# A change to a kernel

A Trainium2 kernel in raw Bass. Each change is traced through the code before it is run; then its result is given, and at the end why.

## The inputs

From the reference program:

~~~python
kernel_name = 'mk_prb_d1_jaxref_r4_43d43f'
_drawn_inputs = setup_inputs
def setup_inputs(seed: int=0):
    np.random.seed(seed)
    _w = jnp.asarray
    def _L0_attn_setup():
        import jax, jax.numpy as jnp
        import numpy as np
        DIM = 256
        B, S = (4, 1024)
        key = jax.random.key(seed)
        ks = jax.random.split(key, 7)
        s = 1.0 / np.sqrt(DIM)
        return {'x': jax.random.normal(ks[0], (B, S, DIM), dtype=jnp.float32), 'wq': jax.random.uniform(ks[1], (DIM, DIM), minval=-s, maxval=s, dtype=jnp.float32), 'bq': jax.random.uniform(ks[2], (DIM,), minval=-s, maxval=s, dtype=jnp.float32), 'wk': jax.random.uniform(ks[3], (DIM, DIM), minval=-s, maxval=s, dtype=jnp.float32), 'bk': jax.random.uniform(ks[4], (DIM,), minval=-s, maxval=s, dtype=jnp.float32), 'wv': jax.random.uniform(ks[5], (DIM, DIM), minval=-s, maxval=s, dtype=jnp.float32), 'bv': jax.random.uniform(ks[6], (DIM,), minval=-s, maxval=s, dtype=jnp.float32)}
    _L0_attn_in = _L0_attn_setup()
    def _L0_ffn_setup():
        import jax, jax.numpy as jnp
        import numpy as np
        ALPHA = 1.0
        key = jax.random.key(seed)
        ks = jax.random.split(key, 7)
        B, S, IN, OUT = (8, 2048, 256, 256)
        RANK, DDIM, UDIM = (4, 100, 50)
        return {'hidden_states': jax.random.normal(ks[0], (B, S, IN), dtype=jnp.float32), 'W': jax.random.normal(ks[1], (OUT, IN), dtype=jnp.float32) * 0.02, 'b': jax.random.normal(ks[2], (OUT,), dtype=jnp.float32) * 0.02, 'lora_down': jax.random.normal(ks[3], (RANK, DDIM), dtype=jnp.float32) * 0.1, 'lora_up': jax.random.normal(ks[4], (UDIM, RANK), dtype=jnp.float32) * 0.1, 'down_aux': jax.random.normal(ks[5], (DDIM, IN), dtype=jnp.float32) * 0.03, 'up_aux': jax.random.normal(ks[6], (OUT, UDIM), dtype=jnp.float32) * 0.03}
    _L0_ffn_in = _L0_ffn_setup()
    _d = {'L0_attn_x': _L0_attn_in['x'], 'L0_attn_wq': _L0_attn_in['wq'], 'L0_attn_bq': _L0_attn_in['bq'], 'L0_attn_wk': _L0_attn_in['wk'], 'L0_attn_bk': _L0_attn_in['bk'], 'L0_attn_wv': _L0_attn_in['wv'], 'L0_attn_bv': _L0_attn_in['bv'], 'L0_ffn_W': _L0_ffn_in['W'], 'L0_ffn_b': _L0_ffn_in['b'], 'L0_ffn_lora_down': _L0_ffn_in['lora_down'], 'L0_ffn_lora_up': _L0_ffn_in['lora_up'], 'L0_ffn_down_aux': _L0_ffn_in['down_aux'], 'L0_ffn_up_aux': _L0_ffn_in['up_aux']}
    _x0 = _d['L0_attn_x']
    _d['L0_attn_x'] = jax.random.normal(jax.random.fold_in(jax.random.key(seed), 1), (8, 1024, 256), dtype=_x0.dtype)
    del _x0
    return _d
def setup_inputs(seed=0):
    import zlib
    import numpy as np
    out = dict(_drawn_inputs(seed))
    spreads = {}
    factors = {'L0_attn_wq': 4.408,
     'L0_attn_bq': 8.0,
     'L0_attn_wk': 4.331,
     'L0_attn_bk': 64.0,
     'L0_ffn_b': 2.923,
     'L0_ffn_lora_down': 2.965,
     'L0_ffn_lora_up': 3.319,
     'L0_ffn_down_aux': 3.093,
     'L0_ffn_up_aux': 3.071,
     'L0_attn_bv': 3.235}
    for name, (base, spread) in spreads.items():
        noise = np.random.default_rng([zlib.crc32(name.encode()), seed]).standard_normal(out[name].shape)
        drawn = base * np.exp(spread * noise) if base else spread * noise
        out[name] = jnp.asarray(drawn.astype(out[name].dtype))
    for name, factor in factors.items():
        out[name] = (out[name] * factor).astype(out[name].dtype)
    return out
~~~

## The kernel

This version passes the check below. Parts that the changes do not touch are left out, as marked.

~~~python
import concourse.bass as bass
from concourse import mybir
from contextlib import ExitStack
def attention_plus_lora_ffn(
    nc: bass.Bass,
    x: bass.AP,
    x_t_in: bass.AP,
    wq: bass.AP,
    wk: bass.AP,
    wv_t: bass.AP,
    bv: bass.AP,
    ffn_w_t: bass.AP,
# ... lines 13 to 17 left out
):
# ... lines 19 to 22 left out
    AXIS = mybir.AxisListType.X
    B, S, D = x.shape
    PT = 128
    BANK = 512
    TILES = S // PT
    DT = D // PT
# ... lines 29 to 31 left out
    RAW = 2
    HELD = TILES - RAW
    ORDER = (4, 5, 6, 7, 2, 3, 0, 1)
    PAIRS = TILES // 2
    ONES = 2
    LINE = 512
    V_ROW = D + 32
    BLOCK = 32
    QUADS = PT // BLOCK
    RANK = 4
    DDIM = down_aux.shape[0]
    UDIM = up_aux_t_in.shape[0]
    SMALL = small_in.shape[1]
    SCALE = float(D) ** -0.5
    EPS = 1e-5
    DMA = 16
# ... lines 48 to 55 left out
    def rows(w):
        return w.rearrange("(t p) n -> p t n", p=PT)
# ... lines 58 to 60 left out
    with ctx:
# ... lines 62 to 67 left out
        def sem(name):
            return ctx.enter_context(nc.semaphore(name))
# ... lines 70 to 72 left out
        lora_down_t = small[0:DDIM, 2 * DT:2 * DT + RANK]
        lora_up_t = small[0:RANK, 2 * DT + RANK:2 * DT + RANK + UDIM]
        bias_all = sb("bias_all", [PT, D])
        identity = sb("identity", [PT, PT])
# ... lines 77 to 81 left out
        vf_hi = operand("vf_hi", [PT, DT, 2 * D])
        vf_lo = operand("vf_lo", [PT, DT, 2 * D])
        e_row = sb("e_row", [PT, D])[:, :]
# ... lines 85 to 89 left out
        xn = x_t[:, :, :].rearrange("p t (n d) -> p (t n) d", d=D)
        prod = sb("prod", [PT, TILES, D])
        stat_rows = prod[:, :, :].rearrange("p (s n) d -> p s (n d)", s=2)
        base = [sb(f"base{i}", [PT, TILES, D]) for i in range(2)]
# ... lines 94 to 101 left out
        e_row_sum = sb("e_row_sum", [PT, 1])
# ... lines 103 to 110 left out
        v_hi = [operand(f"v_hi{i}", [PT, TILES, V_ROW]) for i in range(2)]
        v_lo = [operand(f"v_lo{i}", [PT, TILES, D]) for i in range(2)]
# ... lines 113 to 122 left out
        wk_sb, wq_sb, wv_t_sb, ffn_t_sb = (s[:, i, :].rearrange("p (t n) -> p t n", t=DT) for i in range(4))
        early = base[1]
        bv_all, ffn_b_all = (early[:, i, :] for i in range(2))
        up_aux_t = early[0:UDIM, 2, :]
        bq_wide = early[:, 3, :].rearrange("p (t n) -> p t n", t=DT)
        down_aux_sb = early[0:DDIM, 4, :]
        low_rank = early[0:RANK, 6, :]
        mid_rank = early[0:UDIM, 7, :]
        s_ps = [bank(f"s_ps{i}") for i in range(4)]
        o_ps = [bank(f"o_ps{i}") for i in range(2)]
        g_ps = [bank(f"g_ps{i}") for i in range(2)]
        x0_loaded = [sem(f"x0_loaded{j}") for j in range(4)]
        x_loaded = [sem(f"x_loaded{i}") for i in range(2)]
        x_t_loaded = sem("x_t_loaded")
        wk_loaded = sem("wk_loaded")
        wq_loaded = sem("wq_loaded")
        small_loaded = sem("small_loaded")
        lora_loaded = sem("lora_loaded")
# ... lines 141 to 147 left out
        identity_made = sem("identity_made")
        bq_spread = sem("bq_spread")
        bias_made = sem("bias_made")
        a_mm = sem("a_mm")
        e_row_mm = sem("e_row_mm")
        b_parts_mm = sem("b_parts_mm")
        low_rank_mm = sem("low_rank_mm")
        mid_rank_mm = sem("mid_rank_mm")
# ... lines 156 to 158 left out
        e_row_made = sem("e_row_made")
        b_parts_made = sem("b_parts_made")
        wv_hi_made = sem("wv_hi_made")
        wv_lo_made = sem("wv_lo_made")
        low_rank_made = sem("low_rank_made")
        mid_rank_made = sem("mid_rank_made")
        ffn_summed = sem("ffn_summed")
        ffn_hi_made = sem("ffn_hi_made")
        ffn_lo_made = sem("ffn_lo_made")
# ... lines 168 to 172 left out
        shift_rstd_made = sem("shift_rstd_made")
        xn_made = sem("xn_made")
# ... lines 175 to 181 stand in the diff
        e_shift_made = sem("e_shift_made")
        e_raw_made = sem("e_raw_made")
# ... lines 184 to 195 left out
        first_v_lo_made = sem("first_v_lo_made")
        first_z_mm = sem("first_z_mm")
# ... lines 198 to 203 stand in the diff
        v_lo_made = sem("v_lo_made")
        group_done = sem("group_done")
# ... lines 206 to 215 left out
        shifted = sem("shifted")
# ... lines 217 to 231 left out
        def pair(ap):
            return ap.rearrange("p (m n) -> p m n", m=2)
        TURN_BANKS = (g_ps[0], g_ps[1], g_ps[1], s_ps[3])
# ... lines 235 to 241 stand in the diff
            return len(STAGES) + b
# ... lines 243 to 249 stand in the diff
        def score_bank(n):
            return (s_ps + g_ps + s_ps[0:RAW])[n]
        def sum_bank(b, t):
            if TILES * b + t < TILES * B - QT:
                return o_ps[t % 2]
            return (s_ps[0:2] + o_ps)[t % QT]
        def p_pair(g, parts, j):
            if g < LAST:
                return parts[:, ORDER[2 * j]:ORDER[2 * j] + 2, :]
            places = (xt_hi, xt_lo) if parts is p_hi_sb else (v_lo, v_hi)
            flat = places[j // 2][B % 2][:, :, :].rearrange("p t n -> p (t n)")
            return flat[:, j % 2 * 2 * Q:(j % 2 + 1) * 2 * Q].rearrange("p (t q) -> p t q", t=2)
        def s_pair(j):
            return s[:, ORDER[2 * j]:ORDER[2 * j] + 2, :]
# ... lines 264 to 274 stand in the diff
            for turn in range(c):
                for place in range(4):
                    count += len(groups_at(b, turn, place))
# ... lines 278 to 280 left out
        def _(sp):
            def load_first(j):
                n = TILES // 4
                sp.dma_start(x_sb[0][:, j * n:(j + 1) * n, :],
# ... lines 285 to 297 stand in the diff
                if b > 1:
                    if b - 2 < EARLY:
                        sp.wait_ge(xn_made, PAIRS)
                        sp.wait_ge(first_xn_made, PAIRS)
                    else:
                        sp.wait_ge(stats_made, TILES * (b - 1))
                        sp.wait_ge(prod_made, prods(b - 2))
                    sp.wait_ge(x_bias_made, b - 1)
                sp.dma_start(x_sb[b % 2][:, :, :], x_v[b, :, :].rearrange("p (n d) -> p n d", d=D))\
                  .then_inc(x_loaded[b % 2], DMA)
            def load_t(b):
# ... lines 309 to 315 stand in the diff
            def store(b, c):
                sp.wait_ge(out_made, TILES * b + QT * (c + 1))
                t = slice(QT * c, QT * (c + 1))
                sp.dma_start(out_v[b, :, t, :], base[b % 2][:, t, :]).then_inc(stored[c], DMA)
# ... lines 320 to 329 left out
            for t in range(TILES - QT, TILES):
                sp.wait_ge(out_made, TILES * (B - 1) + t + 1)
                sp.dma_start(out_v[B - 1, :, t, :], base[(B - 1) % 2][:, t, :]).then_inc(last_stored[t % QT], DMA)
            for c in range(CHUNKS):
                sp.wait_ge(stored[c], DMA * (B - (c == CHUNKS - 1)))
            for tile_stored in last_stored:
                sp.wait_ge(tile_stored, DMA)
        @block.gpsimd
        def _(pool):
# ... lines 339 to 343 left out
            nc.gpsimd.affine_select(out=identity[:, :], in_=identity[:, :], compare_op=ALU.not_equal, fill=1.0,
                                    base=0, pattern=[[-1, PT]], channel_multiplier=1).then_inc(identity_made, 1)
# ... lines 346 to 348 left out
            def make_rstd(b, stage=0):
# ... lines 350 to 391 left out
            def make_e_raw(b):
                pool.wait_ge(e_sum_made, TILES * (b + 1))
                pool.wait_ge(e_row_sum_made, 1)
                wait(pool, e_made, b if b > EARLY else 0)
                nc.gpsimd.tensor_tensor(e_scaled[:, :], e_sum[:, :], rstd[b % 2], ALU.mult).then_inc(e_scaled_made, 1)
                nc.gpsimd.tensor_tensor(e_shift[:, :], shift_rstd[b % 2][:, :], e_row_sum[:, :].to_broadcast([PT, TILES]),
                                        ALU.mult).then_inc(e_shift_made, 1)
                pool.wait_ge(e_scaled_made, b - EARLY + 1)
                pool.wait_ge(e_shift_made, b - EARLY + 1)
                nc.gpsimd.tensor_tensor(e_raw[:, :], e_scaled[:, :], e_shift[:, :], ALU.add).then_inc(e_raw_made, 1)
            def norm_x_t(b, h):
                n = 2 * (b - EARLY) + h + 1
                if h == 0:
                    pool.wait_ge(x_t_loaded, DMA * (b - EARLY + 1))
                    pool.wait_ge(stat_rows_made, 2 * (b - EARLY + 1))
                for row, op, made in ((0, ALU.add, mean_off), (1, ALU.mult, x_t_normed)):
                    if row == 1:
                        pool.wait_ge(mean_off, n)
                    nc.gpsimd.tensor_tensor(x_t[:, :, half(h)], x_t[:, :, half(h)],
                                            stat_rows[:, row, half(h)].unsqueeze(1).to_broadcast([PT, DT, S // 2]),
                                            op).then_inc(made, 1)
            def make_xt_lo(b, h):
                pool.wait_ge(xt_hi_made, 2 * (b - EARLY) + h + 1)
                nc.gpsimd.tensor_tensor(xt_lo[b % 2][:, :, half(h)], x_t[:, :, half(h)],
                                        xt_hi[b % 2][:, :, half(h)].bitcast(f32), ALU.subtract)\
                  .then_inc(xt_lo_made, 1)
            def make_p_lo(g, pairs=PAIRS):
                for j in range(pairs):
                    pool.wait_ge(p_hi_made, PAIRS * g + j + 1)
                    nc.gpsimd.tensor_tensor(p_pair(g, p_lo_sb, j), s_pair(j), p_pair(g, p_hi_sb, j).bitcast(f32),
                                            ALU.subtract).then_inc(p_lo_made, 1)
            def shift_raw(g):
                pool.wait_ge(raw_made, RAW * (g + 1))
                pool.wait_ge(top_made, g + 1)
                wait(pool, p_lo_made, PAIRS * g)
                nc.gpsimd.tensor_tensor(s[:, 0:RAW, :], raw[:, :, :],
                                        top[:, :].unsqueeze(1).to_broadcast([PT, RAW, Q]), ALU.subtract)\
                  .then_inc(raw_shifted, 1)
# ... lines 430 to 460 stand in the diff
                shift_raw(CHUNKS * (b + 1))
                if b + 2 < B:
                    norm_x_t(b + 2, 1)
                    make_xt_lo(b + 2, 0)
                    if b + 3 < B:
                        make_rstd(b + 3)
                    make_xt_lo(b + 2, 1)
# ... lines 468 to 475 stand in the diff
                                     scale=rstd[0][:, n:n + 1]).then_inc(xn_made, 1)
            def turned_hi(j):
                act.wait_ge(turned_mm, j + 1)
                nc.scalar.activation(xt_hi[0][:, :, pair_of_columns(j)], two(TURN_BANKS[j][:, :]), ACT.Copy)\
                  .then_inc(turned_hi_made, 1)
            def first_v_hi(j):
                act.wait_ge(first_v_mm, j + 1)
                nc.scalar.activation(v_hi[0][:, 2 * j:2 * j + 2, 0:D], pair(FIRST_V_BANKS[j][:, :]), ACT.Copy)\
                  .then_inc(first_v_hi_made, 1)
# ... lines 485 to 489 left out
            def make_group_hi(b, k):
# ... lines 491 to 494 left out
                else:
                    nc.scalar.activation(v_hi[b % 2][:, k - NT, 0:D], ps[:, 0:D], ACT.Copy).then_inc(group_hi_made, 1)
            def make_groups_hi(b, c, place):
                for k in groups_at(b, c, place):
# ... lines 499 to 508 stand in the diff
                act.wait_ge(e_sum_made, TILES * (b + 1))
                if b >= EARLY:
# ... lines 511 to 522 left out
            def make_xt_hi(b, h):
                act.wait_ge(x_t_normed, 2 * (b - EARLY) + h + 1)
                if h == 0:
                    wait(act, score_mm, TILES * CHUNKS * (b - 1))
                    wait(act, group_mm, groups(b - 2, NG - 1) if b > 2 else 0)
                nc.scalar.activation(xt_hi[b % 2][:, :, half(h)], x_t[:, :, half(h)], ACT.Copy)\
                  .then_inc(xt_hi_made, 1)
            def make_raw(g, n):
                act.wait_ge(tile_max_made, TILES * g + n + 1)
                wait(act, raw_shifted, g)
                nc.scalar.activation(raw[:, n, :], score_bank(n)[:, :], ACT.Copy).then_inc(raw_made, 1)
            def make_p(g, i):
                n = ORDER[i]
                b = g // CHUNKS
                if i < HELD:
                    act.wait_ge(shifted, HELD * g + i + 1)
# ... lines 539 to 541 left out
            def make_p_hi(g, j):
                act.wait_ge(p_made, TILES * g + 2 * j + 2)
# ... lines 544 to 556 stand in the diff
            act.wait_ge(a_mm, 1)
# ... lines 558 to 598 stand in the diff
                if g > 0:
                    make_p_hi(g, 0)
                    make_raw(g + 1, 0)
                    make_p_hi(g, 1)
                    make_groups_hi(b, c, 0)
# ... lines 604 to 610 stand in the diff
                if g + 1 == LAST:
                    make_p_hi(LAST, 0)
                make_groups_hi(b, c, 1)
                make_p(g + 1, 2)
# ... lines 615 to 621 stand in the diff
                for i in range(5, TILES):
                    make_p(g + 1, i)
                if later:
                    make_xt_hi(b + 2, 1)
                make_groups_hi(b, c, 3)
                if c == 0 and b + 1 < B:
                    make_e_sum(b + 1, range(TILES))
                    make_e(b + 1)
        @block.vector
        def _(dve):
            dve.wait_ge(small_loaded, DMA)
# ... lines 633 to 635 left out
            def make_stats(b, tiles):
                wait(dve, mean_var_made, TILES * b)
                for n in tiles:
                    nc.vector.bn_stats(stats[:, n, :], x_sb[b % 2][:, n, :]).then_inc(stats_made, 1)
            def make_mean_var(b, tiles=range(TILES)):
                dve.wait_ge(stats_made, TILES * b + tiles.stop)
                wait(dve, shift_rstd_made, rstd_count(b - 1) if b else 0)
                for n in tiles:
                    nc.vector.bn_aggr(mean_var[:, n, :], stats[:, n, :]).then_inc(mean_var_made, 1)
            def make_first_xn(n):
# ... lines 646 to 657 stand in the diff
                nc.vector.tensor_tensor(xt_lo[0][:, :, columns], two(TURN_BANKS[j][:, :]),
                                        xt_hi[0][:, :, columns].bitcast(f32), ALU.subtract).then_inc(turned_lo_made, 1)
            def first_v_lo(j):
                dve.wait_ge(first_v_hi_made, j + 1)
                tiles = slice(2 * j, 2 * j + 2)
                nc.vector.tensor_tensor(v_lo[0][:, tiles, :], pair(FIRST_V_BANKS[j][:, :]),
                                        v_hi[0][:, tiles, 0:D].bitcast(f32), ALU.subtract).then_inc(first_v_lo_made, 1)
            def make_z_lo(ps, h, d):
                return nc.vector.scalar_tensor_tensor(zt_lo[:, d, half(h)], ps[:, :], z_bias[:, d:d + 1],
                                                      zt_hi[:, d, half(h)].bitcast(f32), ALU.add, ALU.subtract)
            def first_z_lo(k):
# ... lines 669 to 680 stand in the diff
                if k < NT:
                    make_z_lo(ps, *HALVES[k]).then_inc(group_done, 1)
                else:
                    n = k - NT
                    nc.vector.tensor_tensor(v_lo[b % 2][:, n, :], ps[:, 0:D], v_hi[b % 2][:, n, 0:D].bitcast(f32),
                                            ALU.subtract).then_inc(v_lo_made, 1)
                    if n == 0:
                        dve.wait_ge(x_bias_made, b + 1)
# ... lines 689 to 693 left out
            def make_stat_row(b, i):
                dve.wait_ge(stat_cols_made, QUADS * QUADS * (b - EARLY + 1))
                dve.wait_ge(e_sum_made, TILES * b)
                nc.vector.transpose(stat_rows[:, i, :], stat_cols[:, i, :, :].rearrange("p n r -> p (n r)")
                                    .unsqueeze(2).to_broadcast([PT, S // BLOCK, BLOCK])).then_inc(stat_rows_made, 1)
            def make_tile_max(g, n):
                b = g // CHUNKS
                dve.wait_ge(score_mm, TILES * g + n + 1)
                if n == 0:
                    dve.wait_ge(e_made, b + 1)
                    wait(dve, shifted, HELD * g)
                    wait(dve, raw_shifted, g)
                    nc.vector.tensor_scalar(tile_max[:, :], score_bank(n)[:, :], e[b % 2][:, 0:1], None, ALU.add)\
                      .then_inc(tile_max_made, 1)
                else:
                    dve.wait_ge(tile_max_made, TILES * g + n)
                    nc.vector.scalar_tensor_tensor(tile_max[:, :], score_bank(n)[:, :], e[b % 2][:, n:n + 1],
                                                   tile_max[:, :], ALU.add, ALU.max).then_inc(tile_max_made, 1)
# ... lines 712 to 737 left out
            def shift(g, i):
                n = ORDER[i]
                if i == 0:
                    dve.wait_ge(top_made, g + 1)
                if i % 2 == 0:
                    wait(dve, p_lo_made, PAIRS * (g - 1) + i // 2 + 1 if g else 0)
                nc.vector.tensor_tensor(s[:, n, :], score_bank(n)[:, :], top[:, :], ALU.subtract).then_inc(shifted, 1)
            def make_last_p(j):
                if j == 1:
                    dve.wait_ge(p_hi_made, PAIRS * LAST + 2)
# ... lines 748 to 751 left out
                nc.vector.tensor_tensor(p_pair(LAST, p_lo_sb, j), s_pair(j), p_pair(LAST, p_hi_sb, j).bitcast(f32),
                                        ALU.subtract).then_inc(last_p_lo_made, 1)
            def make_out(b, t):
# ... lines 755 to 759 left out
                nc.vector.scalar_tensor_tensor(base[b % 2][:, t, :], o[:, 0:D], p_sum_inv[:, i:i + 1],
                                               base[b % 2][:, t, :], ALU.mult, ALU.add).then_inc(out_made, 1)
            for j in range(2):
# ... lines 763 to 783 stand in the diff
                                           a_hi[:, :, :].rearrange("p t n -> p (t n)").bitcast(f32),
                                           ALU.mult, ALU.subtract).then_inc(a_lo_made, 1)
            first_v_lo(0)
            first_v_lo(1)
# ... lines 788 to 857 stand in the diff
                make_max_col(g + 1)
                spread_max_col(g + 1)
# ... lines 860 to 862 left out
                shift(g + 1, 0)
                shift(g + 1, 1)
                if g + 1 == LAST:
                    shift(g + 1, 2)
                    make_out(b, c * QT + 1)
                    for i in range(3, HELD):
                        shift(g + 1, i)
                else:
                    make_out(b, c * QT)
                    for i in range(2, HELD):
# ... lines 873 to 878 stand in the diff
                make_out(b, c * QT + 2)
                if c == 1 and b + 3 < B:
                    make_stats(b + 3, range(TILES // 2, TILES))
                    make_mean_var(b + 3)
                if g + 1 == LAST:
                    make_last_p(1)
                    make_out(b, c * QT + 3)
# ... lines 886 to 891 stand in the diff
        def _(pe):
            def split_products(ps, left_hi, left_lo, right_hi, right_lo):
                for d in range(DT):
                    nc.tensor.matmul(ps, left_hi(d), right_hi(d), start=(d == 0), stop=False)
                    nc.tensor.matmul(ps, left_hi(d), right_lo(d), start=False, stop=False)
                    mm = nc.tensor.matmul(ps, left_lo(d), right_hi(d), start=False, stop=(d == DT - 1))
                return mm
            def turn(j):
                pe.wait_ge(xn_made, j + 1)
                pe.wait_ge(first_xn_made, j + 1)
# ... lines 902 to 909 stand in the diff
                                                 xn[:, 2 * j + m, d * PT:(d + 1) * PT], identity[:, :])
                mm.then_inc(turned_mm, 1)
            def first_tokens(ps, j, right):
                for m in range(2):
                    t = slice((2 * j + m) * PT, (2 * j + m + 1) * PT)
                    mm = split_products(ps[:, m * D:(m + 1) * D], lambda d: xt_hi[0][:, d, t], lambda d: xt_lo[0][:, d, t],
                                        lambda d: vf_hi[:, d, right], lambda d: vf_lo[:, d, right])
                return mm
            def first_v(j):
# ... lines 919 to 936 stand in the diff
                return split_products(ps[:, :], lambda d: a_hi[:, d, o], lambda d: a_lo[:, d, o],
                                      lambda d: xt_hi[i][:, d, half(h)], lambda d: xt_lo[i][:, d, half(h)])
            def first_z(k):
# ... lines 940 to 942 left out
                pe.wait_ge(turned_lo_made, PAIRS // 2 * (h + 1))
# ... lines 944 to 948 left out
            def group(b, k, shifts=0):
# ... lines 950 to 954 left out
                if k < NT:
                    h, d = HALVES[k]
                    pe.wait_ge(xt_lo_made, 2 * (b - EARLY) + h + 1)
                    mm = z(ps, i, h, d)
                else:
                    n = k - NT
                    t = slice(n * PT, (n + 1) * PT)
                    mm = split_products(ps[:, :], lambda d: xt_hi[i][:, d, t], lambda d: xt_lo[i][:, d, t],
# ... lines 963 to 967 left out
            def scores(g, n):
# ... lines 969 to 976 left out
                if n < 4:
                    wait(pe, shifted, HELD * (g - 1) + 3 + n if g else 0)
                    if g == 0 and n == 3:
                        pe.wait_ge(turned_lo_made, PAIRS)
# ... lines 981 to 992 left out
            def add_pair(g, u, j):
# ... lines 994 to 997 left out
                for m in range(2):
                    n = ORDER[2 * j + m]
# ... lines 1000 to 1007 stand in the diff
                if b == 0 and c == 0 and u == 0:
                    pe.wait_ge(ones_made, 2)
                    pe.wait_ge(first_v_lo_made, PAIRS)
                    pe.wait_ge(first_ffn_added, PAIRS)
                elif c == 0 and u == 0:
# ... lines 1013 to 1015 left out
                for j in range(PAIRS):
                    if u == 0:
                        pe.wait_ge(p_lo_made, PAIRS * g + j + 1)
                    mm = add_pair(g, u, j)
                mm.then_inc(pv_mm, 1)
            def last_p_times_v():
                for j in range(PAIRS // 2):
                    for u in range(QT):
                        if j == 0 and u == 0:
                            pe.wait_ge(p_lo_made, PAIRS * LAST + 1)
                            pe.wait_ge(shifted, HELD * LAST + 4)
                        if j == 0 and u >= 2:
                            pe.wait_ge(out_made, TILES * B - QT + u - 3)
# ... lines 1029 to 1031 left out
                for u in range(QT):
                    for j in range(PAIRS // 2, PAIRS):
                        if u == 0:
# ... lines 1035 to 1056 stand in the diff
                    mm = nc.tensor.matmul(o_ps[1][:, d:d + 1], wq_sb[:, o, d * PT:(d + 1) * PT],
                                          bk_col[:, o:o + 1], start=(o == 0), stop=(o == DT - 1))
            mm.then_inc(b_parts_mm, 1)
            def make_a(d):
                for o in range(DT):
                    mm = nc.tensor.matmul(s_ps[2][:, d * D:(d + 1) * D], wk_sb[:, o, d * PT:(d + 1) * PT], wq_sb[:, o, :],
# ... lines 1063 to 1079 stand in the diff
            mm.then_inc(delta_mm, 1)
            scores(0, 0)
# ... lines 1082 to 1133 left out
~~~

## The check

Each version is built for the chip and then run in the instruction-level simulator with its race detector on. The run must end, and the outputs must be finite and agree with the reference within bounds. A version can fail by a data race, a semaphore race, a deadlock, NaN or inf, wrong values, a read of memory that it has not written, or a refusal by the build. The simulator fills memory that was never written with NaN and refuses most reads of bytes that still belong to an earlier tile.

## Change 1, to the kernel above

~~~diff
--- before.py
+++ after.py
@@ -175,7 +175,6 @@
         first_xn_made = sem("first_xn_made")
         x_bias_made = sem("x_bias_made")
         prod_made = sem("prod_made")
-        late_prod_made = sem("late_prod_made")
         e_sum_made = sem("e_sum_made")
         e_row_sum_made = sem("e_row_sum_made")
         e_scaled_made = sem("e_scaled_made")
@@ -198,6 +197,7 @@
         first_z_hi_made = sem("first_z_hi_made")
         first_z_lo_made = sem("first_z_lo_made")
         first_ffn_mm = sem("first_ffn_mm")
+        first_ffn_copied = sem("first_ffn_copied")
         first_ffn_added = sem("first_ffn_added")
         group_mm = sem("group_mm")
         group_hi_made = sem("group_hi_made")
@@ -235,7 +235,8 @@
         FIRST_V_BANKS = (o_ps[0], g_ps[0], o_ps[0], o_ps[0])
         FIRST_Z_BANKS = (s_ps[0], s_ps[1], o_ps[0], o_ps[1])
         FIRST_FFN_BANKS = (o_ps[0], o_ps[1], o_ps[0], o_ps[1])
-        POOL_PRODS = 2
+        RANK_BANK = s_ps[3]
+        WARM = 24
         def group_bank(k):
             return g_ps[k % 2]
         def rstd_count(b):
@@ -243,7 +244,7 @@
         def stage_of(tile):
             return [first <= tile < end for first, end in STAGES].index(True)
         def prods(b):
-            return PAIRS * b + POOL_PRODS
+            return PAIRS * (b + 1)
         def pair_of_columns(j):
             return slice(2 * j * PT, (2 * j + 2) * PT)
         LAST = CHUNKS * B - 1
@@ -264,11 +265,12 @@
         def groups(b, k):
             return NG * (b - 1) + k + 1
         V_GROUPS = {0: (4, 5), 1: (6, 7), 2: (8, 9), 3: (10, 11)}
+        FIRST_PLACES = [{2: (0, 1), 3: (2, 3)}, V_GROUPS]
         PLACES = [{1: (0, 1), 2: (2, 3)}, V_GROUPS]
         def groups_at(b, c, place):
             if b + 1 == B:
                 return ()
-            return PLACES[c].get(place, ())
+            return (PLACES if b else FIRST_PLACES)[c].get(place, ())
         def groups_begun(g, n):
             b, c = divmod(g, CHUNKS)
             count = groups(b, NG - 1)
@@ -285,13 +287,15 @@
                              x_v[0, :, j * n * D:(j + 1) * n * D].rearrange("p (n d) -> p n d", d=D))\
                   .then_inc(x0_loaded[j], DMA)
             load_first(0)
+            sp.dma_start(wk_sb, rows(wk)).then_inc(wk_loaded, DMA)
+            load_first(1)
+            sp.dma_start(wq_sb, rows(wq)).then_inc(wq_loaded, DMA)
             sp.dma_start(wv_t_sb, rows(wv_t)).then_inc(wv_loaded, DMA)
-            load_first(1)
-            sp.dma_start(wk_sb, rows(wk)).then_inc(wk_loaded, DMA)
-            sp.dma_start(wq_sb, rows(wq)).then_inc(wq_loaded, DMA)
             load_first(2)
             load_first(3)
             sp.dma_start(ffn_t_sb, rows(ffn_w_t)).then_inc(ffn_loaded, DMA)
+            sp.dma_start(down_aux_sb, down_aux).then_inc(lora_loaded, DMA)
+            sp.dma_start(up_aux_t, up_aux_t_in).then_inc(lora_loaded, DMA)
             sp.dma_start(bv_all, row_for_all(bv)).then_inc(bias_loaded, DMA)
             sp.dma_start(ffn_b_all, row_for_all(ffn_b)).then_inc(bias_loaded, DMA)
             def load(b):
@@ -309,7 +313,6 @@
                 if b == EARLY:
                     sp.wait_ge(turned_mm, PAIRS)
                     sp.wait_ge(prod_made, prods(0))
-                    sp.wait_ge(late_prod_made, PAIRS - POOL_PRODS)
                 else:
                     sp.wait_ge(xt_lo_made, 2 * (b - EARLY))
                 sp.dma_start(x_t[:, :, :], x_t_v[b, :, :, :]).then_inc(x_t_loaded, DMA)
@@ -430,31 +433,37 @@
             for stage in range(len(STAGES)):
                 make_rstd(0, stage)
             pool.wait_ge(e_row_made, 1)
-            for j in range(POOL_PRODS):
+            for j in range(PAIRS):
                 make_first_prod(j)
-            make_rstd(1)
             pool.wait_ge(bias_loaded, 2 * DMA)
             nc.gpsimd.tensor_tensor(bias_all[:, :], bv_all, ffn_b_all, ALU.add).then_inc(bias_made, 1)
             pool.wait_ge(bias_made, 1)
             make_x_bias(0)
+            make_rstd(1)
+            pool.wait_ge(ffn_hi_made, 1)
+            nc.gpsimd.tensor_tensor(vf_lo[:, :, D:2 * D], ffn_t_sb, vf_hi[:, :, D:2 * D].bitcast(f32),
+                                    ALU.subtract).then_inc(ffn_lo_made, 1)
             norm_x_t(1, 0)
-            norm_x_t(1, 1)
-            make_xt_lo(1, 0)
             shift_raw(0)
             for b in range(B):
                 make_p_lo(CHUNKS * b)
                 if b == 0:
+                    make_xt_lo(1, 0)
+                    norm_x_t(1, 1)
                     make_xt_lo(1, 1)
-                    make_rstd(2)
                 shift_raw(CHUNKS * b + 1)
                 if b + 1 == B:
                     make_p_lo(LAST, 1)
                     break
                 make_raw_prod(b + 1)
                 if b == 0:
-                    pool.wait_ge(ffn_hi_made, 1)
+                    make_e_raw(1)
+                    pool.wait_ge(first_ffn_added, PAIRS)
                 make_x_bias(b + 1)
-                make_e_raw(b + 1)
+                if b == 0:
+                    make_rstd(2)
+                else:
+                    make_e_raw(b + 1)
                 make_p_lo(CHUNKS * b + 1)
                 if b + 2 < B:
                     norm_x_t(b + 2, 0)
@@ -468,8 +477,6 @@
         @block.scalar
         def _(act):
             act.dma_start(small[:, :], small_in).then_inc(small_loaded, DMA)
-            act.dma_start(down_aux_sb, down_aux).then_inc(lora_loaded, DMA)
-            act.dma_start(up_aux_t, up_aux_t_in).then_inc(lora_loaded, DMA)
             def make_xn(n):
                 act.wait_ge(shift_rstd_made, stage_of(n) + 1)
                 nc.scalar.activation(xn[:, n, :], x_sb[0][:, n, :], ACT.Identity, bias=shift_rstd[0][:, n:n + 1],
@@ -499,10 +506,8 @@
                     make_group_hi(b + 1, k)
             def make_e_sum(b, tiles):
                 for n in tiles:
-                    if n % 2 == 0 and b == 0 and n // 2 >= POOL_PRODS:
-                        act.wait_ge(late_prod_made, n // 2 - POOL_PRODS + 1)
-                    elif n % 2 == 0:
-                        act.wait_ge(prod_made, prods(b - 1) + n // 2 + 1 if b else n // 2 + 1)
+                    if n % 2 == 0:
+                        act.wait_ge(prod_made, prods(b - 1) + n // 2 + 1)
                     nc.scalar.activation(prod[:, n, :], prod[:, n, :], ACT.Copy,
                                          accum_out=e_sum[:, n:n + 1]).then_inc(e_sum_made, 1)
             def make_e(b):
@@ -544,13 +549,13 @@
                 if j == 0:
                     wait(act, pv_mm, QT * g if g < LAST else TILES * (B - 1))
                 nc.scalar.activation(p_pair(g, p_hi_sb, j), s_pair(j), ACT.Copy).then_inc(p_hi_made, 1)
+            def copy_first_ffn(j):
+                act.wait_ge(first_ffn_mm, j + 1)
+                nc.scalar.activation(base[1][:, 2 * j:2 * j + 2, :], pair(FIRST_FFN_BANKS[j][:, :]), ACT.Copy)\
+                  .then_inc(first_ffn_copied, 1)
+            make_xn(0)
             act.wait_ge(wv_loaded, DMA)
             nc.scalar.activation(vf_hi[:, :, 0:D], wv_t_sb, ACT.Copy).then_inc(wv_hi_made, 1)
-            act.wait_ge(low_rank_mm, 1)
-            nc.scalar.activation(low_rank, o_ps[0][0:RANK, 0:D], ACT.Copy).then_inc(low_rank_made, 1)
-            make_xn(0)
-            act.wait_ge(mid_rank_mm, 1)
-            nc.scalar.activation(mid_rank, o_ps[0][0:UDIM, D:2 * D], ACT.Copy).then_inc(mid_rank_made, 1)
             turned_hi(0)
             make_xn(2)
             turned_hi(1)
@@ -558,41 +563,47 @@
             nc.scalar.activation(a_hi[:, :, :], two(s_ps[2][:, :]), ACT.Copy, scale=SCALE).then_inc(a_hi_made, 1)
             first_v_hi(0)
             first_v_hi(1)
+            act.wait_ge(low_rank_mm, 1)
+            nc.scalar.activation(low_rank, RANK_BANK[0:RANK, 0:D], ACT.Copy).then_inc(low_rank_made, 1)
             make_xn(4)
-            make_xn(6)
             act.wait_ge(b_parts_made, 1)
             first_z_hi(0)
-            make_e_sum(0, range(0, 2))
+            make_xn(6)
+            act.wait_ge(mid_rank_mm, 1)
+            nc.scalar.activation(mid_rank, RANK_BANK[0:UDIM, D:2 * D], ACT.Copy).then_inc(mid_rank_made, 1)
             first_z_hi(1)
             turned_hi(2)
             turned_hi(3)
-            make_e_sum(0, range(2, TILES))
+            make_e_sum(0, range(0, 4))
+            first_v_hi(2)
+            make_e_sum(0, range(4, TILES))
             make_e(0)
-            first_v_hi(2)
             first_z_hi(2)
             make_raw(0, 0)
             first_z_hi(3)
-            make_raw(0, 1)
             act.wait_ge(ffn_summed, 1)
             nc.scalar.activation(vf_hi[:, :, D:2 * D], ffn_t_sb, ACT.Copy).then_inc(ffn_hi_made, 1)
+            make_raw(0, 1)
             make_stat_cols(1)
-            make_xt_hi(1, 0)
+            act.wait_ge(bias_made, 1)
+            for j in range(PAIRS - 1):
+                copy_first_ffn(j)
             make_p(0, 0)
             make_p(0, 1)
+            make_p_hi(0, 0)
             first_v_hi(3)
-            make_p_hi(0, 0)
             make_p(0, 2)
             make_p(0, 3)
             make_p_hi(0, 1)
-            make_xt_hi(1, 1)
+            make_raw(1, 0)
             make_p(0, 4)
             make_p(0, 5)
-            make_raw(1, 0)
+            make_raw(1, 1)
             make_p_hi(0, 2)
             make_p(0, 6)
             make_p(0, 7)
             make_p_hi(0, 3)
-            make_raw(1, 1)
+            make_xt_hi(1, 0)
             for g in range(LAST):
                 b, c = divmod(g, CHUNKS)
                 later = c == 1 and b + 2 < B
@@ -604,7 +615,7 @@
                     make_raw(g + 1, 1)
                     make_p_hi(g, 2)
                     make_p_hi(g, 3)
-                if c == 0 and b + 2 < B:
+                if c == (0 if b else 1) and b + 2 < B:
                     make_stat_cols(b + 2)
                 make_p(g + 1, 0)
                 make_p(g + 1, 1)
@@ -615,7 +626,9 @@
                 make_p(g + 1, 3)
                 if g + 1 == LAST:
                     make_p_hi(LAST, 1)
-                if later:
+                if g == 0:
+                    make_xt_hi(1, 1)
+                elif later:
                     make_xt_hi(b + 2, 0)
                 make_p(g + 1, 4)
                 make_groups_hi(b, c, 2)
@@ -646,12 +659,6 @@
                 dve.wait_ge(shift_rstd_made, stage_of(n) + 1)
                 nc.vector.tensor_scalar(xn[:, n, :], x_sb[0][:, n, :], rstd[0][:, n:n + 1], shift_rstd[0][:, n:n + 1],
                                         ALU.mult, ALU.add).then_inc(first_xn_made, 1)
-            def make_late_prod(j):
-                dve.wait_ge(xn_made, j + 1)
-                dve.wait_ge(first_xn_made, j + 1)
-                nc.vector.tensor_tensor(prod[:, 2 * j:2 * j + 2, :], xn[:, 2 * j:2 * j + 2, :],
-                                        e_row.unsqueeze(1).to_broadcast([PT, 2, D]), ALU.mult)\
-                  .then_inc(late_prod_made, 1)
             def turned_lo(j):
                 dve.wait_ge(turned_hi_made, j + 1)
                 columns = pair_of_columns(j)
@@ -669,12 +676,16 @@
                 dve.wait_ge(first_z_hi_made, k + 1)
                 make_z_lo(FIRST_Z_BANKS[k], *HALVES[k]).then_inc(first_z_lo_made, 1)
             def add_first_ffn(j):
-                dve.wait_ge(first_ffn_mm, j + 1)
-                if j == 0:
-                    dve.wait_ge(x_bias_made, 1)
+                if j < PAIRS - 1:
+                    dve.wait_ge(first_ffn_copied, j + 1)
+                    products = base[1][:, 2 * j:2 * j + 2, :]
+                else:
+                    dve.wait_ge(first_ffn_mm, PAIRS)
+                    products = pair(FIRST_FFN_BANKS[j][:, :])
+                dve.wait_ge(x_bias_made, 1)
                 tiles = slice(2 * j, 2 * j + 2)
-                nc.vector.tensor_tensor(base[0][:, tiles, :], pair(FIRST_FFN_BANKS[j][:, :]), base[0][:, tiles, :],
-                                        ALU.add).then_inc(first_ffn_added, 1)
+                nc.vector.tensor_tensor(base[0][:, tiles, :], products, base[0][:, tiles, :], ALU.add)\
+                  .then_inc(first_ffn_added, 1)
             def make_group_lo(b, k):
                 dve.wait_ge(group_hi_made, groups(b, k))
                 ps = group_bank(k)
@@ -763,21 +774,22 @@
                 dve.wait_ge(x0_loaded[j], DMA)
                 make_stats(0, range(2 * j, 2 * j + 2))
                 make_mean_var(0, range(2 * j, 2 * j + 2))
+            make_first_xn(1)
+            dve.wait_ge(e_row_mm, 1)
+            nc.vector.tensor_scalar(e_row, s_ps[3][:, 0:D], SCALE, None, ALU.mult).then_inc(e_row_made, 1)
             dve.wait_ge(wv_hi_made, 1)
             nc.vector.tensor_tensor(vf_lo[:, :, 0:D], wv_t_sb, vf_hi[:, :, 0:D].bitcast(f32), ALU.subtract)\
               .then_inc(wv_lo_made, 1)
-            make_first_xn(1)
-            dve.wait_ge(e_row_mm, 1)
-            nc.vector.tensor_scalar(e_row, s_ps[3][:, 0:D], SCALE, None, ALU.mult).then_inc(e_row_made, 1)
+            make_first_xn(3)
+            turned_lo(0)
             dve.wait_ge(b_parts_mm, 1)
             nc.vector.tensor_scalar(b_parts[:, :], o_ps[1][:, 0:DT + 1], SCALE, None, ALU.mult)\
               .then_inc(b_parts_made, 1)
-            make_first_xn(3)
-            turned_lo(0)
-            for j in range(2, 4):
-                dve.wait_ge(x0_loaded[j], DMA)
-                make_stats(0, range(2 * j, 2 * j + 2))
+            dve.wait_ge(x0_loaded[2], DMA)
+            make_stats(0, range(4, 6))
             turned_lo(1)
+            dve.wait_ge(x0_loaded[3], DMA)
+            make_stats(0, range(6, TILES))
             make_mean_var(0, range(4, TILES))
             dve.wait_ge(a_hi_made, 1)
             nc.vector.scalar_tensor_tensor(a_lo[:, :, :].rearrange("p t n -> p (t n)"), s_ps[2][:, :], SCALE,
@@ -788,70 +800,54 @@
             make_first_xn(5)
             make_first_xn(7)
             first_z_lo(0)
-            make_late_prod(2)
-            make_late_prod(3)
+            dve.wait_ge(x_loaded[1], DMA)
+            make_stats(1, range(0, 2))
             first_z_lo(1)
             turned_lo(2)
             turned_lo(3)
             dve.wait_ge(ffn_loaded, DMA)
             dve.wait_ge(delta_mm, 1)
             nc.vector.tensor_tensor(ffn_t_sb, two(o_ps[1][:, :]), ffn_t_sb, ALU.add).then_inc(ffn_summed, 1)
-            dve.wait_ge(x_loaded[1], DMA)
-            make_stats(1, range(0, 4))
+            make_stats(1, range(2, TILES))
+            first_v_lo(2)
+            make_mean_var(1)
             make_tile_max(0, 0)
-            first_v_lo(2)
-            make_stats(1, range(4, TILES))
-            make_mean_var(1)
             make_tile_max(0, 1)
             first_z_lo(2)
             first_z_lo(3)
-            dve.wait_ge(ffn_hi_made, 1)
-            nc.vector.tensor_tensor(vf_lo[:, :, D:2 * D], ffn_t_sb, vf_hi[:, :, D:2 * D].bitcast(f32),
-                                    ALU.subtract).then_inc(ffn_lo_made, 1)
-            make_tile_max(0, 2)
-            make_tile_max(0, 3)
+            for n in range(2, 7):
+                make_tile_max(0, n)
             make_stat_row(1, 0)
-            make_tile_max(0, 4)
-            make_stat_row(1, 1)
-            make_tile_max(0, 5)
-            nc.vector.tensor_reduce(e_row_sum[:, :], e_row, AXIS, ALU.add).then_inc(e_row_sum_made, 1)
-            make_tile_max(0, 6)
             make_tile_max(0, 7)
             make_max_t(0)
             make_block_max(0)
-            add_first_ffn(0)
             make_max_col(0)
             spread_max_col(0)
-            add_first_ffn(1)
             make_top(0)
-            shift(0, 0)
-            shift(0, 1)
-            shift(0, 2)
-            add_first_ffn(2)
-            shift(0, 3)
-            shift(0, 4)
-            shift(0, 5)
-            add_first_ffn(3)
+            for i in range(HELD):
+                shift(0, i)
+            make_stat_row(1, 1)
+            make_tile_max(1, 0)
+            make_tile_max(1, 1)
             first_v_lo(3)
+            for j in range(PAIRS):
+                add_first_ffn(j)
+                make_tile_max(1, 2 + j)
+            nc.vector.tensor_reduce(e_row_sum[:, :], e_row, AXIS, ALU.add).then_inc(e_row_sum_made, 1)
             for g in range(LAST):
                 b, c = divmod(g, CHUNKS)
                 if g > 0:
                     make_out((g - 1) // CHUNKS, (g - 1) % CHUNKS * QT + QT - 1)
                     make_groups_lo((g - 1) // CHUNKS, (g - 1) % CHUNKS, 3)
-                if b + 2 < B and c == 1:
+                if 0 < b < B - 2 and c == 1:
                     make_stat_row(b + 2, 0)
-                make_tile_max(g + 1, 0)
-                make_tile_max(g + 1, 1)
-                if b + 2 < B and c == 1:
+                if g > 0:
+                    make_tile_max(g + 1, 0)
+                    make_tile_max(g + 1, 1)
+                if 0 < b < B - 2 and c == 1:
                     make_stat_row(b + 2, 1)
                 make_groups_lo(b, c, 0)
-                if g == 0:
-                    dve.wait_ge(x_loaded[0], DMA)
-                for n in range(2, TILES):
-                    if g == 0 and n < 6:
-                        make_stats(2, range(2 * n - 4, 2 * n - 2))
-                    elif g == 0 and n == 6:
-                        make_mean_var(2)
+                for n in range(2 if g else 2 + PAIRS, TILES):
                     make_tile_max(g + 1, n)
                 make_max_t(g + 1)
                 make_block_max(g + 1)
@@ -873,6 +869,9 @@
                         shift(g + 1, i)
                     make_out(b, c * QT + 1)
                 make_groups_lo(b, c, 1)
+                if g == 1:
+                    make_stat_row(2, 0)
+                    make_stat_row(2, 1)
                 if c == 1 and b + 3 < B:
                     dve.wait_ge(x_loaded[(b + 3) % 2], DMA * ((b + 4) // 2))
                     make_stats(b + 3, range(TILES // 2))
@@ -886,6 +885,10 @@
                     make_last_p(2)
                     make_last_p(3)
                 make_groups_lo(b, c, 2)
+                if g == 0:
+                    dve.wait_ge(x_loaded[0], DMA)
+                    make_stats(2, range(TILES))
+                    make_mean_var(2)
             for t in range(TILES - QT, TILES):
                 make_out(B - 1, t)
         @block.tensor
@@ -902,8 +905,7 @@
                 if j == 2:
                     pe.wait_ge(turned_lo_made, 2)
                 elif j == 3:
-                    pe.wait_ge(e_row_made, 1)
-                    pe.wait_ge(b_parts_made, 1)
+                    pe.wait_ge(mid_rank_made, 1)
                 for d in range(DT):
                     for m in range(2):
                         mm = nc.tensor.transpose(TURN_BANKS[j][:, (2 * d + m) * PT:(2 * d + m + 1) * PT],
@@ -919,18 +921,17 @@
                 pe.wait_ge(turned_lo_made, j + 1)
                 if j == 0:
                     pe.wait_ge(wv_lo_made, 1)
-                    pe.wait_ge(mid_rank_made, 1)
                 elif j == 2:
                     pe.wait_ge(first_v_lo_made, 1)
                 elif j == 3:
-                    pe.wait_ge(first_ffn_added, 3)
+                    pe.wait_ge(first_ffn_copied, 3)
                 first_tokens(FIRST_V_BANKS[j], j, slice(0, D)).then_inc(first_v_mm, 1)
             def first_ffn(j):
                 if j == 0:
                     pe.wait_ge(ffn_lo_made, 1)
                     pe.wait_ge(first_z_lo_made, 4)
                 elif j > 1:
-                    pe.wait_ge(first_ffn_added, j - 1)
+                    pe.wait_ge(first_ffn_copied, j - 1)
                 first_tokens(FIRST_FFN_BANKS[j], j, slice(D, 2 * D)).then_inc(first_ffn_mm, 1)
             def z(ps, i, h, d):
                 o = slice(d * PT, (d + 1) * PT)
@@ -1000,8 +1001,8 @@
                     first, last = (j, m) == (0, 0), (j, m) == (PAIRS - 1, 1)
                     hi, lo = p_pair(g, p_hi_sb, j)[:, m, q], p_pair(g, p_lo_sb, j)[:, m, q]
                     nc.tensor.matmul(o[:, 0:D + ONES], hi, v_hi[i][:, n, 0:D + ONES], start=first, stop=False)
-                    nc.tensor.matmul(o[:, 0:D], hi, v_lo[i][:, n, :], start=False, stop=False)
-                    mm = nc.tensor.matmul(o[:, 0:D + ONES], lo, v_hi[i][:, n, 0:D + ONES], start=False, stop=last)
+                    nc.tensor.matmul(o[:, 0:D + ONES], lo, v_hi[i][:, n, 0:D + ONES], start=False, stop=False)
+                    mm = nc.tensor.matmul(o[:, 0:D], hi, v_lo[i][:, n, :], start=False, stop=last)
                 return mm
             def p_times_v(g, u):
                 b, c = divmod(g, CHUNKS)
@@ -1035,22 +1036,20 @@
                             pe.wait_ge(last_p_lo_made, j)
                         mm = add_pair(LAST, u, j)
                     mm.then_inc(pv_mm, 1)
-            pe.wait_ge(small_loaded, DMA)
-            pe.wait_ge(lora_loaded, 2 * DMA)
-            nc.tensor.matmul(o_ps[0][0:RANK, 0:D], lora_down_t, down_aux_sb,
-                             start=True, stop=True).then_inc(low_rank_mm, 1)
+            pe.wait_ge(identity_made, 1)
+            for _ in range(WARM):
+                nc.tensor.transpose(s_ps[2][:, 0:PT], identity[:, :], identity[:, :])
             pe.wait_ge(bq_spread, DT)
             pe.wait_ge(wk_loaded, DMA)
             for o in range(DT):
                 mm = nc.tensor.matmul(s_ps[3][:, 0:D], bq_wide[:, o, :], wk_sb[:, o, :],
                                       start=(o == 0), stop=(o == DT - 1))
             mm.then_inc(e_row_mm, 1)
+            pe.wait_ge(small_loaded, DMA)
             for o in range(DT):
                 nc.tensor.matmul(o_ps[1][:, DT:DT + 1], bq_wide[:, o, :], bk_col[:, o:o + 1],
                                  start=(o == 0), stop=(o == DT - 1))
-            pe.wait_ge(low_rank_made, 1)
-            nc.tensor.matmul(o_ps[0][0:UDIM, D:2 * D], lora_up_t, low_rank,
-                             start=True, stop=True).then_inc(mid_rank_mm, 1)
+            turn(0)
             pe.wait_ge(wq_loaded, DMA)
             for d in range(DT):
                 for o in range(DT):
@@ -1063,17 +1062,22 @@
                                           start=(o == 0), stop=(o == DT - 1))
                 return mm
             make_a(0)
-            pe.wait_ge(identity_made, 1)
-            turn(0)
+            turn(1)
             make_a(1).then_inc(a_mm, 1)
-            turn(1)
             first_v(0)
             first_v(1)
+            pe.wait_ge(lora_loaded, 2 * DMA)
+            pe.wait_ge(e_row_made, 1)
+            nc.tensor.matmul(RANK_BANK[0:RANK, 0:D], lora_down_t, down_aux_sb,
+                             start=True, stop=True).then_inc(low_rank_mm, 1)
             first_z(0)
+            pe.wait_ge(low_rank_made, 1)
+            nc.tensor.matmul(RANK_BANK[0:UDIM, D:2 * D], lora_up_t, low_rank,
+                             start=True, stop=True).then_inc(mid_rank_mm, 1)
             first_z(1)
             turn(2)
             turn(3)
-            pe.wait_ge(mid_rank_made, 1)
+            pe.wait_ge(b_parts_made, 1)
             for d in range(DT):
                 mm = nc.tensor.matmul(o_ps[1][:, d * D:(d + 1) * D], mid_rank[:, d * PT:(d + 1) * PT], up_aux_t,
                                       start=True, stop=True)
~~~

### Trace

1. The diff, in order.
- Semaphores: `late_prod_made` goes, `first_ffn_copied` comes.
- Constants: `POOL_PRODS` goes; `RANK_BANK = s_ps[3]`, `WARM = 24`; `prods(b)` becomes 4(b+1).
- `FIRST_PLACES` moves batch 0's z groups from places 1, 2 to places 2, 3.
- SP: load order, both lora loads join, `load_t(1)` loses one wait.
- Pool: four first products, later `make_rstd(1)`, `ffn_lo` arrives, `norm_x_t`, `make_xt_lo`, `make_e_raw(1)` and `make_rstd(2)` move.
- ACT: low rank steps move to bank `s_ps[3]`, `copy_first_ffn` writes `base[1]` tiles 0 to 5, several calls move.
- DVE: late products and `ffn_lo` leave; `add_first_ffn` reads `base[1]` for j<3; tile maxima of g=1 begin before the loop; stat rows and `make_stats(2)` move.
- PE: 24 warm transposes into `s_ps[2]`, low rank products move, `turn(0)` is earlier, waits on `first_ffn_copied`, and the last two products of `add_pair` swap.

2. Products. Pool now makes j=0..3, so `prod_made` reaches 4 = `prods(0)`. `make_e_sum(0)` waits for 0+n//2+1, that is 1..4; batch 1 waits for 5..8. `load_t(1)` overwrites `xn` after `turned_mm` 4 and `prod_made` 4, which cover both remaining readers, PE and Pool. The counts agree.

3. Bank `s_ps[3]`. Writers in PE order: e_row, low rank, mid rank, `turn(3)`, later scores. Low rank waits `e_row_made`, mid rank waits `low_rank_made`, `turn(3)` waits `mid_rank_made`. Each previous reader has finished, so no two engines meet there. The 24 transposes go to `s_ps[2]` after `identity_made`; nobody reads them, and `make_a` begins with `start=(o == 0)` on the same queue, where MATMULs complete in program order.

4. Does the early part deadlock? `turn(0)` needs `make_xn(0)` and `make_first_xn(1)`, first on their queues after the statistics. ACT then runs `turned_hi(0)`, DVE `turned_lo(0)`. Low rank needs `e_row_made`, before `vf_lo` on DVE. Mid rank needs ACT's copy, which precedes `make_xn(4)`. `first_z_hi(0)` needs `b_parts_made`, and `wq_loaded` comes before that matmul. No cycle appears in the printed lines.

5. `copy_first_ffn`. It writes `base[1]` tiles 0..5, which hold `bv_all`, `ffn_b_all`, `up_aux_t`, `bq_wide`, `down_aux_sb`. ACT waits `bias_made` for the first two; for the rest `first_ffn_mm` follows `ffn_lo_made`, which follows `delta_mm` and all earlier PE reads. `low_rank` and `mid_rank` are tiles 6 and 7, untouched. Pool's `make_x_bias(1)` waits `first_ffn_added` PAIRS, so DVE has read the copies. On PSUM, `first_ffn(2)` waits for copy 1 (`o_ps[0]`), `first_ffn(3)` for copy 2 (`o_ps[1]`), `first_v(3)` for copy 3. Ordered.

6. Pool against DVE. `norm_x_t(1, 0)` waits for two stat rows; `make_stat_row(1, 1)` stands after `shift(0, i)`, whose waits for g=0 are only `top_made`. So Pool gets past it, then `shift_raw(0)` lets `make_tile_max(1, 0)` go (it waits `raw_shifted` 1). `make_xt_lo(1, 1)` waits for ACT's `make_xt_hi(1, 1)` after `make_p(1, 3)`, needing only DVE shifts with `p_lo_made` up to 3, already there. `make_e_raw(1)` waits for e_sum 16, made at the end of ACT's g=0 trip, whose `make_p(1, 7)` needs `shift_raw(1)`, ahead of it on Pool. `make_rstd(2)` needs DVE's end of g=0. At g=1, `make_stat_row(2, ...)` precedes nothing Pool must supply first. No cycle, though PE's order in the left-out lines 1082 on decides whether `make_tile_max(1, 4)` may precede `add_first_ffn(3)`.

7. `ffn_lo` moved from DVE to Pool. It reads `ffn_t_sb`. Where do those bytes lie? `wk_sb, wq_sb, wv_t_sb, ffn_t_sb = (s[:, i, :]... for i in range(4))`, so `ffn_t_sb` is `s[:, 3, :]`. Who overwrites it? `shift(0, i)` writes `s[:, n, :]` with n = ORDER[i] = 4, 5, 6, 7, 2, 3. So `shift(0, 5)` on DVE writes exactly the bytes Pool reads. Formerly DVE itself read them earlier on its own queue, with its result ahead of the shifts.

8. Is the new read ordered before that write? `shift(0, 5)` waits for nothing itself: `i == 0` waits `top_made` 1, and the `p_lo_made` wait has target 0 for g=0. No printed DVE line waits `ffn_lo_made`. Indirect routes: Pool signals after the read are `mean_off`, `x_t_normed`, `raw_shifted`; DVE meets `raw_shifted` first in `make_tile_max(1, 0)`, after the shifts. `x_bias_made` and `shift_rstd_made` are raised before the read. ACT's `raw_made` and `stat_cols_made` up to that shift come from work that does not wait for the low part.

9. PE remains: `first_ffn(0)` waits `ffn_lo_made`, and DVE's `make_tile_max(0, 7)` waits `score_mm` 8. If `first_ffn(0)` stood before `scores(0, 7)` on PE, the read would be ordered. Those lines are left out. In the old DVE order `add_first_ffn(0)` came only after `make_tile_max(0, 7)`, `make_max_t(0)` and `make_block_max(0)`, filling time in the softmax chain; this fits products issued after the scores. In the new one Pool makes `ffn_lo` after `make_x_bias(0)` and `make_rstd(1)`, which fits only if PE does not need it before the scores. The neighbour tile 2, `wv_t_sb`, is safe: ACT's reader is covered by `wv_hi_made`, and DVE's own read by DVE's later waits on its own increments, such as `tile_max_made`.

10. The other `vf_lo` half: Pool writes columns D:2D, PE waits `ffn_lo_made`. Operands are SBUF only, legal for GpSimd.

11. `add_pair`: the first product still has `start` and covers D+ONES columns; the last now covers D only. The Trainium skill's PSUM page says that `last_mm` has no observable effect on hardware and that hardware allows a synchronised read of a partial sum, so on a chip the sum columns stay right.

12. Groups: `groups_at` totals are unchanged for batch 0 (four z groups in chunk 0). `make_groups_lo(0, 0, 2)` follows ACT's place 2, needing shifts already done; xt_lo half 1 for groups 2, 3 comes from step 6. Holds.

13. Weighing. The one uncovered access is Pool's read of `s[:, 3, :]` against DVE's `shift(0, 5)`. Engines are unsynchronised, so only the unseen place of `first_ffn(0)` could order it, and the shape of the code suggests it does not. Next is a deadlock by PE order in step 6, less likely. The forecast is a data race on `ffn_t_sb`.

Verdict before the run: it fails with a data race (chance of passing: 32 in 100).

### Result

The version failed with a data race.

~~~text
RaceCondition: Single-core race (core 0)
WRITE(s) without proper synchronization with prior op READ(s) which is Pool instruction #35, but this WRITE is only synchronized with Pool instructions through #33.
Prior Instruction I-212 :  PL TensorTensor wait:S[ffn_hi_made]>=1 out=[dt.float32r@vf_lo_set+256:[[1024, 128], [512, 2], [1, 256]]] in=[dt.float32@s_set+1536:[[4096, 128], [1, 512]], dt.float32@vf_hi_set+256:[[1024, 128], [512, 2], [1, 256]]] op=AluOpType.subtract  update:S[ffn_lo_made]++1
Current Instruction I-1809 : DVE TensorTensor out=[dt.float32@s_set+1536:[[4096, 128], [1, 512]]] in=[dt.float32@s_ps3_set:[[512, 128], [1, 512]], dt.float32@tile_max_set:[[512, 128], [1, 512]]] op=AluOpType.subtract  update:S[shifted]++1
~~~

## Trying a fix

Steps 7 and 8 found it: DVE I-1809, `shift(0, 5)` into `s[:, 3, :]`, meets the read by Pool instruction #35 (I-212, `ffn_lo_made`), while DVE is synchronized through #33. The repair owes DVE a wait for that read; directly before this shift delays no other one.

~~~diff
--- before.py
+++ after.py
@@ -825,6 +825,8 @@
             spread_max_col(0)
             make_top(0)
-            for i in range(HELD):
+            for i in range(HELD - 1):
                 shift(0, i)
+            dve.wait_ge(ffn_lo_made, 1)
+            shift(0, HELD - 1)
             make_stat_row(1, 1)
             make_tile_max(1, 0)
~~~

`ffn_lo_made` rises once, after the Pool read, so the write is ordered. Before that read Pool needs `bias_made`, `make_rstd(1)` and `ffn_hi_made`, whose DVE inputs `make_mean_var(1)`, `first_z_lo` and `ffn_summed` stand earlier; `make_stat_row(1, 1)` is needed only later by `norm_x_t(1, 0)`. A cycle is unlikely. The main risk is a second fault behind the first, in the moved stat rows, rstd or group steps, whose waits are partly left out. Chance of passing: 76 in 100.

The patched version passed the check.

The pass confirms that ordering DVE's `shift(0, 5)` after Pool's read removes the race and adds no deadlock; the patched version was not run on a chip. It cures the fault and keeps the subtraction on Pool. DVE's queue may stand at that wait. "delays no other one" holds for the five shifts before it; `make_stat_row(1, 1)` and the later shifts stand behind it. Waiting before the loop would also order the pair.

## Why change 1 failed

Engines synchronise only through semaphores, as the Trainium skill's page "The Big Picture" says, so a read moved to another queue loses the order that its old queue, with the waits on it, gave it. Before the change DVE did the `vf_lo[:, :, D:2 * D]` subtraction itself, well ahead of its shifts. A later `shift(g, 5)` stands behind `make_tile_max(1, 0)`, whose `raw_shifted` Pool raises after the read.

A chip could take shifted scores as weights if Pool ran late. Harm there is possible but depends on timing; not run.

The trace in hindsight. The forecast was right. Steps 7 and 8 decided it. Step 8's list of Pool's signals after the read leaves out `xt_lo_made` and `p_lo_made`. Neither orders the pair: DVE's first wait for `p_lo_made` with a target above 0 is in `shift(1, 0)`, and no printed DVE line waits for `xt_lo_made`. Step 9 rested on left-out PE lines and guessed that `first_ffn(0)` comes after the scores. Its "fits only if" is too strong: the DVE work that Pool needs before the read stands ahead of `make_tile_max(0, 7)`, so Pool's order alone does not exclude the other place. The message settles that no such route ordered the pair. Step 6's deadlock doubt also rested on those lines; the patched version passed with PE's order of calls unchanged. Step 6 also miscounts: `make_p(1, 3)` needs `shift(1, 3)`, and the shifts up to it have `p_lo_made` targets of 1 and 2, not 3. Shifts are not all it needs either, since `make_out(0, 0)` stands before `shift(1, 2)` on DVE. Pool runs all of `make_p_lo(0)` before `make_xt_lo(1, 1)`, so the low parts are there all the same.

To carry over. When a computation moves to another engine, look up which buffer its operand aliases, and find a wait on the moved instruction's own semaphore, or on one ordered after it, before any other engine next writes those bytes.
